# Start-up reworked: initial-state product in its own PSUM columns and added to the first step on VectorE, bias split moved to GpSimd, warm-up and load order changed

A Trainium2 kernel in raw Bass, reviewed for correctness before it was run.

## The reference

~~~python
import numpy as np
import jax
import jax.numpy as jnp
def _softmax(x, axis=-1):
    return jax.nn.softmax(x, axis=axis)
def _gelu(x):
    return jax.nn.gelu(x, approximate=True)
def _silu(x):
    return jax.nn.silu(x)
def _sigmoid(x):
    return jax.nn.sigmoid(x)
def _layernorm(x, axis=-1, eps=1e-05):
    m = jnp.mean(x, axis=axis, keepdims=True)
    v = jnp.var(x, axis=axis, keepdims=True)
    return (x - m) / jnp.sqrt(v + eps)
def _scatter_add(tgt, idx, src, axis=0):
    return tgt.at[idx].add(src)
def _segment_sum(src, seg, n):
    return jax.ops.segment_sum(src, seg, n)
kernel_name = 'mk_cond_resid_d2_seqx_r4_9b525d'
def setup_inputs(seed: int=0):
    np.random.seed(seed)
    _w = jnp.asarray
    def _rec_inputs():
        import jax
        import jax.numpy as jnp
        _rk = jax.random.key(seed)
        x = -0.000125 + 0.9999 * jax.random.normal(jax.random.fold_in(_rk, 1), (8, 256, 256), jnp.float32)
        _lenS = 256 - jax.random.randint(jax.random.fold_in(_rk, 7), (8,), 0, max(1, 256 // 4) + 1, jnp.int32)
        _lenS2 = 256 - jax.random.randint(jax.random.fold_in(_rk, 8), (8,), 0, max(1, 256 // 4) + 1, jnp.int32)
        cond_1024 = -0.00493535 + 1.00056 * jax.random.normal(jax.random.fold_in(_rk, 11), (8, 256), jnp.float32)
        return (x, cond_1024)
    x, cond_1024 = _rec_inputs()
    def _L0_cond_setup():
        import jax, jax.numpy as jnp
        import numpy as np
        def _lstm(x, h0, Wx, Wh, b):
            H = h0.shape[1]
            xW = jnp.einsum('ntd,dk->ntk', x, Wx) + b
            c0 = jnp.zeros_like(h0)
            def step(carry, xw_t):
                prev_h, prev_c = carry
                a = xw_t + prev_h @ Wh
                i = jax.nn.sigmoid(a[:, :H])
                f = jax.nn.sigmoid(a[:, H:2 * H])
                o = jax.nn.sigmoid(a[:, 2 * H:3 * H])
                g = jnp.tanh(a[:, 3 * H:])
                next_c = f * prev_c + i * g
                next_h = o * jnp.tanh(next_c)
                return ((next_h, next_c), next_h)
            _, hs = jax.lax.scan(step, (h0, c0), jnp.swapaxes(xW, 0, 1))
            return jnp.swapaxes(hs, 0, 1)
        key = jax.random.key(seed)
        k_x, k_h0, k_wx, k_wh = jax.random.split(key, 4)
        N, T, D, H = (64, 128, 256, 256)
        x = jax.random.normal(k_x, (N, T, D), dtype=jnp.float32)
        h0 = jax.random.normal(k_h0, (N, H), dtype=jnp.float32)
        Wx = jax.random.normal(k_wx, (D, 4 * H), dtype=jnp.float32) / jnp.sqrt(jnp.float32(D))
        Wh = jax.random.normal(k_wh, (H, 4 * H), dtype=jnp.float32) / jnp.sqrt(jnp.float32(H))
        b = jnp.zeros((4 * H,), dtype=jnp.float32)
        return {'x': x, 'h0': h0, 'Wx': Wx, 'Wh': Wh, 'b': b}
    _L0_cond_all = _L0_cond_setup()
    _L0_cond_in = {k: v for k, v in _L0_cond_all.items() if k in ('Wx', 'Wh', 'b')}
    del _L0_cond_all
    def _L1_cond_setup():
        import jax, jax.numpy as jnp
        import numpy as np
        IN_FEATURES = 256
        OUT_FEATURES = 256
        BATCH = 32
        SEQ = 256
        EPS = 1e-08
        key = jax.random.key(seed)
        k1, k2, k3 = jax.random.split(key, 3)
        Efou = jax.random.normal(k1, (BATCH, SEQ, IN_FEATURES), dtype=jnp.float32)
        y = jax.random.normal(k2, (BATCH, IN_FEATURES), dtype=jnp.float32)
        weight = jax.random.normal(k3, (IN_FEATURES, OUT_FEATURES), dtype=jnp.float32)
        return {'Efou': Efou, 'y': y, 'weight': weight}
    _L1_cond_all = _L1_cond_setup()
    _L1_cond_in = {k: v for k, v in _L1_cond_all.items() if k in ('weight',)}
    del _L1_cond_all
    return {'x': x, 'cond_1024': cond_1024, 'L0_cond_Wx': _L0_cond_in['Wx'], 'L0_cond_Wh': _L0_cond_in['Wh'], 'L0_cond_b': _L0_cond_in['b'], 'L1_cond_weight': _L1_cond_in['weight']}
def reference(x, cond_1024, L0_cond_Wx, L0_cond_Wh, L0_cond_b, L1_cond_weight):
    import jax
    import jax.numpy as jnp
    def _L0_cond_ref(x, h0, Wx, Wh, b):
        import jax, jax.numpy as jnp
        import numpy as np
        def _lstm(x, h0, Wx, Wh, b):
            H = h0.shape[1]
            xW = jnp.einsum('ntd,dk->ntk', x, Wx) + b
            c0 = jnp.zeros_like(h0)
            def step(carry, xw_t):
                prev_h, prev_c = carry
                a = xw_t + prev_h @ Wh
                i = jax.nn.sigmoid(a[:, :H])
                f = jax.nn.sigmoid(a[:, H:2 * H])
                o = jax.nn.sigmoid(a[:, 2 * H:3 * H])
                g = jnp.tanh(a[:, 3 * H:])
                next_c = f * prev_c + i * g
                next_h = o * jnp.tanh(next_c)
                return ((next_h, next_c), next_h)
            _, hs = jax.lax.scan(step, (h0, c0), jnp.swapaxes(xW, 0, 1))
            return jnp.swapaxes(hs, 0, 1)
        return _lstm(x, h0, Wx, Wh, b)
    def _L1_cond_ref(Efou, y, weight):
        import jax, jax.numpy as jnp
        import numpy as np
        IN_FEATURES = 256
        OUT_FEATURES = 256
        BATCH = 32
        SEQ = 256
        EPS = 1e-08
        scale = 1.0 / np.sqrt(np.float32(weight.shape[0]))
        ys = y * scale
        d = jax.lax.rsqrt(jnp.einsum('bi,io->bo', ys * ys, weight * weight) + EPS)
        out = jnp.einsum('bsi,io->bso', Efou * ys[:, None, :], weight) * d[:, None, :]
        return out
    x = x + _L0_cond_ref(x, cond_1024, L0_cond_Wx, L0_cond_Wh, L0_cond_b)
    x = x + _L1_cond_ref(x, cond_1024, L1_cond_weight)
    return x
_drawn_inputs = setup_inputs
def setup_inputs(seed=0):
    import zlib
    import numpy as np
    out = dict(_drawn_inputs(seed))
    spreads = {'L0_cond_b': (0.0, 0.1)}
    factors = {}
    for name, (base, spread) in spreads.items():
        noise = np.random.default_rng([zlib.crc32(name.encode()), seed]).standard_normal(out[name].shape)
        drawn = base * np.exp(spread * noise) if base else spread * noise
        out[name] = jnp.asarray(drawn.astype(out[name].dtype))
    for name, factor in factors.items():
        out[name] = (out[name] * factor).astype(out[name].dtype)
    return out
~~~

## The kernel before

This version passed the check below.

~~~python
import concourse.bass as bass
from concourse import mybir
from contextlib import ExitStack
F32 = mybir.dt.float32
F16 = mybir.dt.float16
BF16 = mybir.dt.bfloat16
I32 = mybir.dt.int32
ALU = mybir.AluOpType
ACT = mybir.ActivationFunctionType
AX = mybir.AxisListType
P = 128
BT = 16
GATES = 4
EPS = 1e-8
WIN = 4
L0 = 2
NEWTON = 4
WU = (7, 8, 6)
def lstm_modulated_residual(
    nc: bass.Bass,
    x: bass.AP,
    cond: bass.AP,
    Wx: bass.AP,
    Wh: bass.AP,
    b: bass.AP,
    W1: bass.AP,
    out: bass.AP,
):
    N, T, D = x.shape
    HID = D
    KC = D // P
    NB = T // BT
    G4 = GATES * HID
    assert N * BT == P and D == 2 * P and NB % 2 == 0 and NB >= 6
    HALVES = range(KC)
    IFO = 3 * HID
    ctx = ExitStack()
    with ctx:
        def sb(name, shape, dt=F32):
            return ctx.enter_context(nc.sbuf_tensor(name, shape, dt))
        def pb(name, shape, dt=F32):
            return ctx.enter_context(nc.psum_tensor(name, shape, dt))
        def sem(name):
            return ctx.enter_context(nc.semaphore(name))
        wx_sb = sb("wx_sb", [P, KC, G4])
        wh_sb = sb("wh_sb", [P, KC, G4])
        wh_hi = sb("wh_hi", [P, KC, G4], F16)
        wh_lo = sb("wh_lo", [P, KC, G4], F16)
        w1_sb = sb("w1_sb", [P, KC, D])
        w1_sq = sb("w1_sq", [P, KC, D])
        QUAD = 32
        ROWS = GATES * KC
        bias_rows = sb("bias_rows", [3 * QUAD, P])
        bias_rest = sb("bias_rest", [3 * QUAD, P])
        bias_parts = sb("bias_parts", [3 * QUAD, P], BF16)
        bias_sel = sb("bias_sel", [3 * QUAD, ROWS, P], BF16)
        warm = sb("warm", [P, 512], BF16)
        ident = sb("ident", [P, P])
        row_max = sb("row_max", [P, KC])
        all_max = sb("all_max", [P, KC])
        top = sb("top", [P, 1])
        max_pow2 = sb("max_pow2", [P, 1])
        scale_w = sb("scale_w", [P, 1])
        scale_ifo = sb("scale_ifo", [P, 1])
        scale_g = sb("scale_g", [P, 1])
        unscale = sb("unscale", [P, 1])
        cond_sb = sb("cond_sb", [N, D])
        condT = sb("condT", [P, KC, N])
        h0T = sb("h0T", [P, 2, KC, N])
        ys = sb("ys", [P, KC, N])
        ys_sq = sb("ys_sq", [P, KC, N])
        ys_rep = sb("ys_rep", [P, KC, BT, N])
        ys_sq_rep = sb("ys_sq_rep", [P, KC, BT, N])
        sq_sum = sb("sq_sum", [P, D])
        half_sum = sb("half_sum", [P, D])
        demod = sb("demod", [P, D])
        demod_sq = sb("demod_sq", [P, D])
        x_in = sb("x_in", [P, 2, D])
        XT = sb("XT", [P, 2, KC, BT, N])
        H_all = sb("H_all", [P, 2, KC, BT, N])
        XR = sb("XR", [P, KC, P])
        R = sb("R", [P, KC, P])
        Z = sb("Z", [P, KC, P])
        y_sb = sb("y_sb", [P, D])
        r_sb = sb("r_sb", [P, D])
        yd_sb = sb("yd_sb", [P, D])
        o_sb = sb("o_sb", [P, 2, D])
        tg = [[sb(f"tg{q}{h}", [P, 4, N]) for h in HALVES] for q in range(2)]
        to = [sb(f"to{q}", [P, KC, N]) for q in range(2)]
        uv = [[sb(f"uv{q}{h}", [P, 2, N]) for h in HALVES] for q in range(2)]
        tc = [[sb(f"tc{q}{h}", [P, N]) for h in HALVES] for q in range(2)]
        H_hi = [sb(f"H_hi{h}", [P, WIN, WIN, N], F16) for h in HALVES]
        H_lo = [sb(f"H_lo{h}", [P, WIN, WIN, N], F16) for h in HALVES]
        ifg_ps = [[pb(f"ifg_ps{q}{h}", [P, 4, BT, N]) for h in HALVES] for q in range(2)]
        o_ps = [pb(f"o_ps{q}", [P, 2 * KC, BT, N]) for q in range(2)]
        turn_ps = pb("turn_ps", [P, 512])
        xT_ps = turn_ps[:, 0:KC * P]
        r_ps = turn_ps[:, KC * P:2 * KC * P]
        y_ps = pb("y_ps", [P, 512])
        x_loaded = [sem(f"x_loaded{q}") for q in range(2)]
        wx_loaded = sem("wx_loaded")
        wh_loaded = [sem(f"wh_loaded{k}") for k in range(KC)]
        b_loaded = sem("b_loaded")
        w1_loaded = sem("w1_loaded")
        cond_loaded = sem("cond_loaded")
        out_stored = [sem(f"out_stored{q}") for q in range(2)]
        warm_set = sem("warm_set")
        bias_cleared = sem("bias_cleared")
        sel_zero = sem("sel_zero")
        sel_ready = sem("sel_ready")
        ident_zero = sem("ident_zero")
        ident_ready = sem("ident_ready")
        prep = sem("prep")
        max_ready = sem("max_ready")
        allmax_ready = sem("allmax_ready")
        unscale_ready = sem("unscale_ready")
        condT_ready = sem("condT_ready")
        ys_ready = sem("ys_ready")
        h0_ready = sem("h0_ready")
        wx_scaled = [sem(f"wx_scaled{k}") for k in range(KC)]
        bias_ready = sem("bias_ready")
        scale_ready = sem("scale_ready")
        hi_ready = sem("hi_ready")
        split_ready = sem("split_ready")
        c0_ready = sem("c0_ready")
        ysq_ready = sem("ysq_ready")
        norm_in = sem("norm_in")
        norm_sums = sem("norm_sums")
        sums_copied = sem("sums_copied")
        pool_prep = sem("pool_prep")
        gates_ready = [sem(f"gates_ready{h}") for h in HALVES]
        tg_ready = [sem(f"tg_ready{h}") for h in HALVES]
        o_summed = sem("o_summed")
        uv_ready = [sem(f"uv_ready{h}") for h in HALVES]
        c_ready = [sem(f"c_ready{h}") for h in HALVES]
        tc_ready = [sem(f"tc_ready{h}") for h in HALVES]
        hi_made = [sem(f"hi_made{h}") for h in HALVES]
        full_made = [sem(f"full_made{h}") for h in HALVES]
        lo_made = [sem(f"lo_made{h}") for h in HALVES]
        x_turned = sem("x_turned")
        XT_ready = sem("XT_ready")
        XR_ready = sem("XR_ready")
        R_ready = sem("R_ready")
        Z_ready = sem("Z_ready")
        l1_ready = sem("l1_ready")
        l1_copied = sem("l1_copied")
        yd_ready = sem("yd_ready")
        o_ready = sem("o_ready")
        x_rows = x.rearrange("s t d -> t s d")
        out_rows = out.rearrange("s t d -> t s d")
        w_view = "(k p) n -> p k n"
        XW_CHUNKS = GATES * 3
        block = ctx.enter_context(nc.Block())
        @block.sync
        def _(sp):
            def load_x(n, q):
                sp.dma_start(x_in[:, q, :], x_rows[bass.ds(n * BT, BT)]).then_inc(x_loaded[q], 16)
            def block_io(n, q, first=False, ahead=2):
                if ahead >= 2:
                    sp.wait_ge(x_turned, n + 1)
                    load_x(n + 2, q)
                if not first:
                    sp.wait_ge(o_ready, n)
                    sp.dma_start(out_rows[bass.ds((n - 1) * BT, BT)], o_sb[:, 1 - q, :]).then_inc(out_stored[1 - q], 16)
            for k in range(KC):
                sp.dma_start(wh_sb[:, k, :], Wh[k * P:(k + 1) * P, :]).then_inc(wh_loaded[k], 16)
            sp.dma_start(wx_sb[:], Wx.rearrange(w_view, p=P)).then_inc(wx_loaded, 16)
            load_x(1, 1)
            block_io(0, 0, first=True)
            block_io(1, 1)
            with sp.Fori(1, NB // 2 - 1) as j:
                block_io(2 * j, 0)
                block_io(2 * j + 1, 1)
            block_io(NB - 2, 0, ahead=1)
            block_io(NB - 1, 1, ahead=0)
            sp.wait_ge(o_ready, NB)
            sp.dma_start(out_rows[(NB - 1) * BT:], o_sb[:, 1, :]).then_inc(out_stored[1], 16)
            for q in range(2):
                sp.wait_ge(out_stored[q], 16 * NB // 2)
        @block.scalar
        def _(act):
            act.dma_start(cond_sb[:], cond).then_inc(cond_loaded, 16)
            act.dma_start(x_in[:, 0, :], x_rows[0:BT]).then_inc(x_loaded[0], 16)
            act.wait_ge(bias_cleared, 1)
            for i in range(3):
                act.dma_start(bias_rows[QUAD * i:QUAD * i + ROWS, :], b.rearrange("(r n) -> r n", n=P)).then_inc(b_loaded, 16)
            act.dma_start(w1_sb[:], W1.rearrange(w_view, p=P)).then_inc(w1_loaded, 16)
            def copy_xT(n, q, piece):
                w = KC * P // 4
                flat = XT[:, q].rearrange("p k t s -> p (k t s)")
                ins = nc.scalar.mul(flat[:, piece * w:(piece + 1) * w], xT_ps[:, piece * w:(piece + 1) * w], 2.0)
                if piece == 3:
                    ins.then_inc(XT_ready, 1)
            def copy_l1(piece):
                w = D // 4
                at = slice(piece % 4 * w, (piece % 4 + 1) * w)
                if piece < 4:
                    nc.scalar.copy(y_sb[:, at], y_ps[:, at])
                else:
                    ins = nc.scalar.mul(r_sb[:, at], r_ps[:, at], 0.5)
                    if piece == 7:
                        ins.then_inc(l1_copied, 1)
            def side(n, q, s, first=False, ahead=2):
                if first and s == 1:
                    act.wait_ge(norm_sums, 1)
                    nc.scalar.copy(sq_sum[:], y_ps[:, 0:D]).then_inc(sums_copied, 1)
                if not first and 7 <= s < 11:
                    if s == 7:
                        if not isinstance(n, int) or n > 1:
                            act.wait_ge(o_ready, n - 1)
                        act.wait_ge(l1_ready, n)
                    copy_l1(2 * (s - 7))
                    copy_l1(2 * (s - 7) + 1)
                if ahead >= 2 and 12 <= s < 14:
                    if s == 12:
                        act.wait_ge(XR_ready, n + 1)
                        act.wait_ge(x_turned, n + 3)
                    copy_xT(n + 2, q, 2 * (s - 12))
                    copy_xT(n + 2, q, 2 * (s - 12) + 1)
            def steps(n, q, **edge):
                for s in range(BT):
                    r = s % 2
                    for h in HALVES:
                        act.wait_ge(gates_ready[h], n * BT + s + 1)
                        nc.scalar.activation(tg[r][h][:, 0:3, :], ifg_ps[q][h][:, 0:3, s, :], ACT.Tanh,
                                             scale=unscale_reg).then_inc(tg_ready[h], 1)
                    act.wait_ge(o_summed, n * BT + s + 1)
                    nc.scalar.activation(to[r][:], o_ps[q][:, 0:KC, s, :], ACT.Tanh,
                                         scale=unscale_reg)
                    for h in HALVES:
                        act.wait_ge(c_ready[h], n * BT + s + 1)
                        nc.scalar.activation(tc[r][h][:], tg[1 - r][h][:, 3, :], ACT.Tanh,
                                             scale=0.5).then_inc(tc_ready[h], 1)
                    side(n, q, s, **edge)
            def first_x(n):
                act.wait_ge(x_turned, n + 1)
                for piece in range(4):
                    copy_xT(n, n, piece)
            first_x(0)
            act.wait_ge(wx_loaded, 16)
            act.wait_ge(scale_ready, 1)
            nc.scalar.mul(wx_sb[:, 0, 0:IFO], wx_sb[:, 0, 0:IFO], scale_ifo[:]).then_inc(wx_scaled[0], 1)
            nc.scalar.mul(wx_sb[:, 0, IFO:G4], wx_sb[:, 0, IFO:G4], scale_g[:]).then_inc(wx_scaled[0], 1)
            first_x(1)
            unscale_reg = ctx.enter_context(act.register("unscale_reg"))
            nc.scalar.reg_load(unscale_reg, unscale[0:1, 0:1].bitcast(I32))
            steps(0, 0, first=True)
            steps(1, 1)
            with act.Fori(1, NB // 2 - 1) as j:
                steps(2 * j, 0)
                steps(2 * j + 1, 1)
            steps(NB - 2, 0, ahead=1)
            steps(NB - 1, 1, ahead=0)
        @block.vector
        def _(dve):
            count = [0]
            def done(ins):
                count[0] += 1
                ins.then_inc(prep, 1)
                dve.wait_ge(prep, count[0])
            nc.vector.memset(warm[:], 0.0).then_inc(warm_set, 1)
            nc.vector.memset(bias_rows[:], 0.0).then_inc(bias_cleared, 1)
            for h in HALVES:
                nc.vector.memset(tg[0][h][:, 3, :], 0.0).then_inc(c0_ready, 1)
                for part in (H_hi, H_lo):
                    nc.vector.memset(part[h][:].rearrange("p w t s -> p (w t s)").bitcast(I32), 0).then_inc(c0_ready, 1)
            dve.wait_ge(condT_ready, 1)
            condT_ps = y_ps[:, 0:KC * N].rearrange("p (k s) -> p k s", k=KC)
            nc.vector.tensor_copy(condT[:], condT_ps)
            nc.vector.tensor_scalar(ys[:], condT_ps, float(D) ** -0.5, None, ALU.mult).then_inc(ys_ready, 1)
            dve.wait_ge(b_loaded, 48)
            done(nc.vector.tensor_copy(bias_parts[:], bias_rows[:]))
            done(nc.vector.tensor_tensor(bias_rest[:], bias_rows[:], bias_parts[:], ALU.subtract))
            second, third = slice(QUAD, 2 * QUAD), slice(2 * QUAD, 3 * QUAD)
            nc.vector.tensor_copy(bias_parts[second, :], bias_rest[second, :])
            done(nc.vector.tensor_copy(bias_parts[third, :], bias_rest[third, :]))
            done(nc.vector.tensor_tensor(bias_rest[third, :], bias_rest[third, :], bias_parts[third, :], ALU.subtract))
            done(nc.vector.tensor_copy(bias_parts[third, :], bias_rest[third, :]))
            for k in range(KC):
                dve.wait_ge(wh_loaded[k], 16)
                nc.vector.tensor_reduce(row_max[:, k:k + 1], wh_sb[:, k, :], AX.X, ALU.max,
                                        apply_absolute_value=True).then_inc(max_ready, 1)
            dve.wait_ge(allmax_ready, 1)
            done(nc.vector.tensor_reduce(top[:], all_max[:], AX.X, ALU.max))
            done(nc.vector.tensor_scalar(max_pow2[:].bitcast(I32), top[:].bitcast(I32), 0x7F800000, None, ALU.bitwise_and))
            done(nc.vector.tensor_scalar(unscale[:], max_pow2[:], 2.0 ** -30, 2.0 ** -14, ALU.max, ALU.mult))
            done(nc.vector.reciprocal(scale_w[:], unscale[:]))
            nc.vector.tensor_scalar(scale_ifo[:], scale_w[:], 0.25, None, ALU.mult)
            nc.vector.tensor_scalar(scale_g[:], scale_w[:], 0.5, None, ALU.mult).then_inc(scale_ready, 1)
            dve.wait_ge(scale_ready, 1)
            nc.vector.tensor_scalar(bias_parts[:], bias_parts[:], scale_w[0:3 * QUAD, :], None, ALU.mult).then_inc(bias_ready, 1)
            for v, scale in enumerate((scale_ifo, scale_g)):
                nc.vector.tensor_scalar(h0T[:, v], condT[:], scale[:], 2.0, ALU.mult, ALU.mult).then_inc(h0_ready, 1)
            dve.wait_ge(wx_loaded, 16)
            nc.vector.tensor_scalar(wx_sb[:, 1, 0:IFO], wx_sb[:, 1, 0:IFO], scale_ifo[:], None, ALU.mult).then_inc(wx_scaled[1], 1)
            nc.vector.tensor_scalar(wx_sb[:, 1, IFO:G4], wx_sb[:, 1, IFO:G4], scale_g[:], None, ALU.mult).then_inc(wx_scaled[1], 1)
            for cols, scale in ((slice(0, IFO), scale_ifo), (slice(IFO, G4), scale_g)):
                ins = nc.vector.tensor_scalar(wh_hi[:, :, cols], wh_sb[:, :, cols], scale[:], None, ALU.mult)
                ins.then_inc(hi_ready, 1)
            dve.wait_ge(hi_ready, 2)
            for cols, scale in ((slice(0, IFO), scale_ifo), (slice(IFO, G4), scale_g)):
                nc.vector.scalar_tensor_tensor(out=wh_lo[:, :, cols], in0=wh_sb[:, :, cols], scalar=scale[:],
                                               in1=wh_hi[:, :, cols], op0=ALU.mult,
                                               op1=ALU.subtract).then_inc(split_ready, 1)
            def cell(n, h, s):
                r = s % 2
                dve.wait_ge(tg_ready[h], n * BT + s + 1)
                nc.vector.scalar_tensor_tensor(out=uv[r][h][:], in0=tg[r][h][:, 0:2, :], scalar=1.0,
                                               in1=tg[r][h][:, 2:4, :], op0=ALU.add,
                                               op1=ALU.mult).then_inc(uv_ready[h], 1)
                dve.wait_ge(uv_ready[h], n * BT + s + 1)
                nc.vector.scalar_tensor_tensor(out=tg[1 - r][h][:, 3, :], in0=uv[r][h][:, 1, :], scalar=0.5,
                                               in1=uv[r][h][:, 0, :], op0=ALU.mult,
                                               op1=ALU.add).then_inc(c_ready[h], 1)
            def hidden_hi(n, h, s):
                r = s % 2
                dve.wait_ge(tc_ready[h], n * BT + s + 1)
                w = (s + 1) % WIN
                nc.vector.scalar_tensor_tensor(out=H_hi[h][:, w, w, :], in0=to[r][:, h, :], scalar=1.0, in1=tc[r][h][:],
                                               op0=ALU.add, op1=ALU.mult).then_inc(hi_made[h], 1)
            def hidden(n, q, h, s):
                r = s % 2
                nc.vector.scalar_tensor_tensor(out=H_all[:, q, h, s, :], in0=to[r][:, h, :], scalar=1.0, in1=tc[r][h][:],
                                               op0=ALU.add, op1=ALU.mult).then_inc(full_made[h], 1)
            def hidden_lo(n, q, h, s):
                w = (s + 1) % WIN
                dve.wait_ge(full_made[h], n * BT + s + 1)
                nc.vector.tensor_tensor(H_lo[h][:, w, w, :], H_all[:, q, h, s, :], H_hi[h][:, w, w, :],
                                        ALU.subtract).then_inc(lo_made[h], 1)
            def steps(n, q, first=False):
                for s in range(BT):
                    for h in HALVES:
                        cell(n, h, s)
                    if s == 0 and not first and not (isinstance(n, int) and n < 2):
                        dve.wait_ge(R_ready, n - 1)
                    hidden_hi(n, 0, s)
                    hidden(n, q, 0, s)
                    hidden_hi(n, 1, s)
                    hidden(n, q, 1, s)
                    hidden_lo(n, q, 0, s)
                    hidden_lo(n, q, 1, s)
            dve.wait_ge(c0_ready, 3 * KC)
            steps(0, 0, first=True)
            steps(1, 1)
            with dve.Fori(1, NB // 2 - 1) as j:
                steps(2 * j, 0)
                steps(2 * j + 1, 1)
            steps(NB - 2, 0)
            steps(NB - 1, 1)
            dve.wait_ge(XR_ready, NB)
            dve.wait_ge(l1_ready, NB - 1)
            for h in HALVES:
                dve.wait_ge(full_made[h], NB * BT)
            flat = "p k t s -> p (k t s)"
            Rf = R[:].rearrange("p k m -> p (k m)")
            nc.vector.tensor_tensor(Rf, H_all[:, 1].rearrange(flat), XR[:].rearrange("p k m -> p (k m)"),
                                    ALU.add).then_inc(R_ready, 1)
            dve.wait_ge(R_ready, NB)
            nc.vector.tensor_tensor(Z[:].rearrange("p k m -> p (k m)"), Rf, ys_rep[:].rearrange(flat),
                                    ALU.mult).then_inc(Z_ready, 1)
            dve.wait_ge(o_ready, NB - 1)
            dve.wait_ge(out_stored[1], 8 * (NB - 2))
            dve.wait_ge(l1_ready, NB)
            nc.vector.tensor_tensor(yd_sb[:], y_ps[:, 0:D], demod[:], ALU.mult).then_inc(yd_ready, 1)
            dve.wait_ge(yd_ready, NB)
            nc.vector.scalar_tensor_tensor(out=o_sb[:, 1, :], in0=r_ps, scalar=0.5, in1=yd_sb[:], op0=ALU.mult,
                                           op1=ALU.add).then_inc(o_ready, 1)
        @block.gpsimd
        def _(pool):
            nc.gpsimd.memset(ident[:], 0.0).then_inc(ident_zero, 1)
            pool.wait_ge(ident_zero, 1)
            nc.gpsimd.affine_select(out=ident[:], in_=ident[:], compare_op=ALU.not_equal, fill=1.0, base=0,
                                    pattern=[[-1, P]], channel_multiplier=1).then_inc(ident_ready, 1)
            nc.gpsimd.memset(bias_sel[:], 0.0).then_inc(sel_zero, 1)
            pool.wait_ge(sel_zero, 1)
            for g, (rows, factor) in enumerate((((0, 3 * KC), 0.5), ((3 * KC, ROWS), 1.0))):
                for i in range(3):
                    if i > 0:
                        pool.wait_ge(sel_ready, 3 * g + i)
                    part = bias_sel[:, rows[0]:rows[1], :]
                    nc.gpsimd.affine_select(out=part, in_=part, compare_op=ALU.not_equal, fill=factor,
                                            base=-QUAD * i - rows[0], pattern=[[-1, rows[1] - rows[0]], [0, P]],
                                            channel_multiplier=1).then_inc(sel_ready, 1)
            pool.wait_ge(max_ready, KC)
            nc.gpsimd.partition_all_reduce(all_max[:], row_max[:], P, bass.bass_isa.ReduceOp.max).then_inc(allmax_ready, 1)
            count = [0]
            def done(ins):
                count[0] += 1
                ins.then_inc(pool_prep, 1)
                pool.wait_ge(pool_prep, count[0])
            pool.wait_ge(ys_ready, 1)
            done(nc.gpsimd.tensor_tensor(ys_sq[:], ys[:], ys[:], ALU.mult))
            for k in range(KC):
                nc.gpsimd.tensor_copy(ys_sq_rep[:, k], ys_sq[:, k:k + 1, :].to_broadcast([P, BT, N])).then_inc(norm_in, 1)
            pool.wait_ge(w1_loaded, 16)
            nc.gpsimd.tensor_tensor(w1_sq[:], w1_sb[:], w1_sb[:], ALU.mult).then_inc(norm_in, 1)
            for k in range(KC):
                nc.gpsimd.tensor_scalar(ys_rep[:, k], ys[:, k:k + 1, :].to_broadcast([P, BT, N]), 0.5, None,
                                        ALU.mult).then_inc(ysq_ready, 1)
            def modulate(n, q):
                pool.wait_ge(XT_ready, n + 2)
                for h in HALVES:
                    pool.wait_ge(full_made[h], (n + 1) * BT)
                if not isinstance(n, int) or n > 0:
                    pool.wait_ge(l1_ready, n)
                flat = "p k t s -> p (k t s)"
                Rf = R[:].rearrange("p k m -> p (k m)")
                pool.wait_ge(XR_ready, n + 1)
                nc.gpsimd.tensor_tensor(Rf, H_all[:, q].rearrange(flat), XR[:].rearrange("p k m -> p (k m)"),
                                        ALU.add).then_inc(R_ready, 1)
                pool.wait_ge(R_ready, n + 1)
                nc.gpsimd.tensor_tensor(Z[:].rearrange("p k m -> p (k m)"), Rf, ys_rep[:].rearrange(flat),
                                        ALU.mult).then_inc(Z_ready, 1)
                keep_x(1 - q)
            def keep_x(q):
                nc.gpsimd.tensor_copy(XR[:].rearrange("p k m -> p (k m)"),
                                      XT[:, q].rearrange("p k t s -> p (k t s)")).then_inc(XR_ready, 1)
            def finish(n, q):
                pool.wait_ge(l1_copied, n + 1)
                nc.gpsimd.tensor_tensor(yd_sb[:], y_sb[:], demod[:], ALU.mult).then_inc(yd_ready, 1)
                pool.wait_ge(yd_ready, n + 1)
                if not isinstance(n, int) or n > 1:
                    pool.wait_ge(out_stored[q], 8 * (n - q))
                nc.gpsimd.tensor_tensor(o_sb[:, q, :], yd_sb[:], r_sb[:], ALU.add).then_inc(o_ready, 1)
            pool.wait_ge(XT_ready, 1)
            keep_x(0)
            pool.wait_ge(ysq_ready, 2)
            pool.wait_ge(sums_copied, 1)
            done(nc.gpsimd.tensor_scalar(sq_sum[:], sq_sum[:], EPS, None, ALU.add))
            nc.gpsimd.tensor_scalar(half_sum[:], sq_sum[:], 0.5, None, ALU.mult)
            done(nc.gpsimd.tensor_scalar(demod[:].bitcast(I32), sq_sum[:].bitcast(I32), -0.5, float(0x5F3759DF), ALU.mult, ALU.add))
            for _ in range(NEWTON):
                done(nc.gpsimd.tensor_tensor(demod_sq[:], demod[:], demod[:], ALU.mult))
                done(nc.gpsimd.tensor_tensor(demod_sq[:], demod_sq[:], half_sum[:], ALU.mult))
                done(nc.gpsimd.tensor_scalar(demod_sq[:], demod_sq[:], -1.0, 1.5, ALU.mult, ALU.add))
                done(nc.gpsimd.tensor_tensor(demod[:], demod[:], demod_sq[:], ALU.mult))
            for n in range(2):
                modulate(n, n)
                finish(n, n)
            with pool.Fori(1, NB // 2 - 1) as j:
                for q in range(2):
                    modulate(2 * j + q, q)
                    finish(2 * j + q, q)
            modulate(NB - 2, 0)
            finish(NB - 2, 0)
        @block.tensor
        def _(pe):
            def turn_x(n, q):
                pe.wait_ge(x_loaded[q], 8 * (n - q) + 16)
                for k in range(KC):
                    ins = nc.tensor.transpose(xT_ps[:, k * P:(k + 1) * P], x_in[:, q, k * P:(k + 1) * P], ident[:])
                ins.then_inc(x_turned, 1)
            def gate_at(q, h, gate):
                col = (0, 1, 3, 2)[gate] * HID + h * P
                to = ifg_ps[q][h][:, gate] if gate < 3 else o_ps[q][:, h]
                return to, slice(col, col + P)
            def opens_bank(h, gate):
                return gate == 0 or (gate == 3 and h == 0)
            def gates_from_x(q, piece, clear=True):
                h, rest = divmod(piece, GATES * KC)
                gate, k = divmod(rest, KC)
                to, cols = gate_at(q, h, gate)
                return nc.tensor.matmul(to.rearrange("p t s -> p (t s)"), wx_sb[:, k, cols],
                                 XT[:, q, k].rearrange("p t s -> p (t s)"),
                                 start=clear and k == 0 and opens_bank(h, gate), stop=True,
                                 skip_group_check=True)
            def gates_from_bias(q, piece, clear=False):
                h, gate = divmod(piece, GATES)
                to, _ = gate_at(q, h, gate)
                row = (0, 1, 3, 2)[gate] * KC + h
                nc.tensor.matmul(to.rearrange("p t s -> p (t s)"), bias_parts[:], bias_sel[:, row, :],
                                 start=clear and opens_bank(h, gate), stop=True, skip_group_check=True)
            def l1_product(k, half):
                cols = slice(half * P, (half + 1) * P)
                nc.tensor.matmul(y_ps[:, cols], Z[:, k], w1_sb[:, k, cols], start=(k == 0), stop=(k == KC - 1))
            def l1_turn():
                for k in range(KC):
                    ins = nc.tensor.transpose(r_ps[:, k * P:(k + 1) * P], R[:, k], ident[:])
                ins.then_inc(l1_ready, 1)
            XP = KC * GATES * KC
            def side(n, q, s, first=False, ahead=2):
                if ahead >= 1:
                    if s == 0:
                        pe.wait_ge(XT_ready, n + 2)
                    gates_from_x(1 - q, s)
                    if s >= BT // 2:
                        gates_from_bias(1 - q, s - BT // 2)
                if ahead >= 2 and s == 11:
                    if not first:
                        pe.wait_ge(l1_copied, n)
                    turn_x(n + 2, q)
                if not first:
                    if s == L0:
                        pe.wait_ge(Z_ready, n)
                    if L0 <= s < L0 + 4:
                        l1_product((s - L0) % 2, (s - L0) // 2)
                    if s == L0 + 4:
                        l1_turn()
            def recurrence(n, q, s):
                t = n * BT + s
                window = slice(s - s % WIN, s - s % WIN + WIN)
                def products(k, h, part, w, gates=range(3)):
                    for gate in gates:
                        to, cols = gate_at(q, h, gate)
                        ins = nc.tensor.matmul(to[:, window, :], w[:, k, cols], part[k][:, s % WIN],
                                               start=False, stop=True, skip_group_check=True)
                    return ins
                def hi_products(k, h):
                    products(k, h, H_hi, wh_hi)
                    products(k, h, H_hi, wh_lo)
                pe.wait_ge(hi_made[0], t)
                hi_products(0, 0)
                pe.wait_ge(tg_ready[1], t)
                hi_products(0, 1)
                pe.wait_ge(hi_made[1], t)
                hi_products(1, 0)
                pe.wait_ge(lo_made[0], t)
                products(0, 0, H_lo, wh_hi)
                pe.wait_ge(lo_made[1], t)
                products(1, 0, H_lo, wh_hi).then_inc(gates_ready[0], 1)
                products(0, 1, H_lo, wh_hi)
                hi_products(1, 1)
                products(1, 1, H_lo, wh_hi).then_inc(gates_ready[1], 1)
                for k in range(KC):
                    for part, w in ((H_hi, wh_hi), (H_hi, wh_lo), (H_lo, wh_hi)):
                        for h in HALVES:
                            ins = products(k, h, part, w, [3])
                ins.then_inc(o_summed, 1)
            def steps(n, q, **edge):
                for s in range(BT):
                    if s == 1 and edge.get("first"):
                        pe.wait_ge(split_ready, 2)
                    if s > 0 or not edge.get("first"):
                        recurrence(n, q, s)
                    side(n, q, s, **edge)
            def from_h0(h, gate):
                to, cols = gate_at(0, h, gate)
                for k in range(KC):
                    nc.tensor.matmul(to[:, 0, :], wh_sb[:, k, cols], h0T[:, gate == 2, k], start=False, stop=True,
                                     skip_group_check=True)
            def warm_up(times):
                for _ in range(times):
                    nc.tensor.matmul(o_ps[1].rearrange("p a t s -> p (a t s)")[:], warm[:, 0:P], warm[:], start=True, stop=True)
            pe.wait_ge(warm_set, 1)
            warm_up(WU[0])
            pe.wait_ge(ident_ready, 1)
            pe.wait_ge(cond_loaded, 16)
            for k in range(KC):
                ins = nc.tensor.transpose(y_ps[:, k * N:(k + 1) * N], cond_sb[:, k * P:(k + 1) * P], ident[0:N, 0:N])
            ins.then_inc(condT_ready, 1)
            turn_x(0, 0)
            warm_up(WU[1])
            pe.wait_ge(XT_ready, 1)
            turn_x(1, 1)
            warm_up(WU[2])
            pe.wait_ge(sel_ready, 6)
            pe.wait_ge(bias_ready, 1)
            for row in range(ROWS):
                gates_from_bias(0, row, clear=True)
            pe.wait_ge(h0_ready, 2)
            for gate in range(GATES):
                for h in HALVES:
                    from_h0(h, gate)
            for k in range(KC):
                for gate in range(GATES):
                    pe.wait_ge(wx_scaled[k], 2)
                    for h in HALVES:
                        ins = gates_from_x(0, (GATES * h + gate) * KC + k, clear=False)
                        if k == KC - 1 and gate == 2:
                            ins.then_inc(gates_ready[h], 1)
            ins.then_inc(o_summed, 1)
            pe.wait_ge(norm_in, 3)
            for k in range(KC):
                ins = nc.tensor.matmul(y_ps[:, 0:D], ys_sq_rep[:, k].rearrange("p t s -> p (t s)"), w1_sq[:, k],
                                       start=(k == 0), stop=(k == KC - 1))
            ins.then_inc(norm_sums, 1)
            steps(0, 0, first=True)
            steps(1, 1)
            with pe.Fori(1, NB // 2 - 1) as j:
                steps(2 * j, 0)
                steps(2 * j + 1, 1)
            steps(NB - 2, 0, ahead=1)
            steps(NB - 1, 1, ahead=0)
            pe.wait_ge(Z_ready, NB)
            pe.wait_ge(l1_copied, NB - 1)
            for half in range(2):
                for k in range(KC):
                    l1_product(k, half)
            l1_turn()
_INS = ['x', 'cond_1024', 'L0_cond_Wx', 'L0_cond_Wh', 'L0_cond_b', 'L1_cond_weight']
_OUTS = [((8, 256, 256), 'float32')]
def kernel(**inputs):
    import numpy as _np
    import concourse.bacc as _bacc
    from concourse import mybir as _mybir
    from concourse.bass_utils import run_bass_kernel_spmd as _run
    nc = _bacc.Bacc("TRN2", target_bir_lowering=False, num_devices=1)
    arrays, args = {}, []
    for name in _INS:
        a = _np.ascontiguousarray(inputs[name])
        arrays[f"in_{name}_dram"] = a
        args.append(nc.dram_tensor(f"in_{name}_dram", a.shape, _mybir.dt.from_np(a.dtype), kind="ExternalInput").ap())
    for i, (shape, dtype) in enumerate(_OUTS):
        dt = _mybir.dt.from_np(_np.dtype(dtype))
        args.append(nc.dram_tensor(f"out_{i}_dram", shape, dt, kind="ExternalOutput").ap())
    lstm_modulated_residual(nc, *args)
    r = _run(nc, [arrays], core_ids=[0])
    got = tuple(r.results[0][f"out_{i}_dram"] for i in range(len(_OUTS)))
    return got[0]
~~~

## The change

The change shortens the path to the first LSTM step. The initial-state product now uses unscaled `h0T` and `wh_sb`, so it can run as soon as each half of Wh lands, before the weight maximum is known. Its result sits in spare columns of `y_ps`, is scaled into `h0_gates`, and is added to the x and bias sums in `first_gates`, which ScalarE reads for step 0. The bias split moves from VectorE to GpSimd, its load moves to the sync queue, and the warm-up matmuls are spread between the new products.

~~~diff
--- before.py
+++ after.py
@@ -14,9 +14,9 @@
 EPS = 1e-8
 WIN = 4
 L0 = 2
 NEWTON = 4
-WU = (7, 8, 6)
+WU = (7, 2, 1, 1)
 def lstm_modulated_residual(
     nc: bass.Bass,
     x: bass.AP,
     cond: bass.AP,
@@ -64,10 +64,11 @@
         scale_ifo = sb("scale_ifo", [P, 1])
         scale_g = sb("scale_g", [P, 1])
         unscale = sb("unscale", [P, 1])
         cond_sb = sb("cond_sb", [N, D])
-        condT = sb("condT", [P, KC, N])
         h0T = sb("h0T", [P, 2, KC, N])
+        first_gates = sb("first_gates", [P, KC, GATES, N])
+        h0_gates = sb("h0_gates", [P, KC, GATES, N])
         ys = sb("ys", [P, KC, N])
         ys_sq = sb("ys_sq", [P, KC, N])
         ys_rep = sb("ys_rep", [P, KC, BT, N])
         ys_sq_rep = sb("ys_sq_rep", [P, KC, BT, N])
@@ -96,8 +97,10 @@
         turn_ps = pb("turn_ps", [P, 512])
         xT_ps = turn_ps[:, 0:KC * P]
         r_ps = turn_ps[:, KC * P:2 * KC * P]
         y_ps = pb("y_ps", [P, 512])
+        condT_ps = y_ps[:, 0:KC * N].rearrange("p (k s) -> p k s", k=KC)
+        h0_ps = y_ps[:, D:D + KC * GATES * N].rearrange("p (h g s) -> p h g s", h=KC, g=GATES)
         x_loaded = [sem(f"x_loaded{q}") for q in range(2)]
         wx_loaded = sem("wx_loaded")
         wh_loaded = [sem(f"wh_loaded{k}") for k in range(KC)]
         b_loaded = sem("b_loaded")
@@ -116,8 +119,11 @@
         unscale_ready = sem("unscale_ready")
         condT_ready = sem("condT_ready")
         ys_ready = sem("ys_ready")
         h0_ready = sem("h0_ready")
+        h0_summed = sem("h0_summed")
+        h0_scaled = sem("h0_scaled")
+        first_summed = sem("first_summed")
         wx_scaled = [sem(f"wx_scaled{k}") for k in range(KC)]
         bias_ready = sem("bias_ready")
         scale_ready = sem("scale_ready")
         hi_ready = sem("hi_ready")
@@ -163,8 +169,11 @@
                     sp.wait_ge(o_ready, n)
                     sp.dma_start(out_rows[bass.ds((n - 1) * BT, BT)], o_sb[:, 1 - q, :]).then_inc(out_stored[1 - q], 16)
             for k in range(KC):
                 sp.dma_start(wh_sb[:, k, :], Wh[k * P:(k + 1) * P, :]).then_inc(wh_loaded[k], 16)
+            sp.wait_ge(bias_cleared, 1)
+            for i in range(3):
+                sp.dma_start(bias_rows[QUAD * i:QUAD * i + ROWS, :], b.rearrange("(r n) -> r n", n=P)).then_inc(b_loaded, 16)
             sp.dma_start(wx_sb[:], Wx.rearrange(w_view, p=P)).then_inc(wx_loaded, 16)
             load_x(1, 1)
             block_io(0, 0, first=True)
             block_io(1, 1)
@@ -180,11 +189,8 @@
         @block.scalar
         def _(act):
             act.dma_start(cond_sb[:], cond).then_inc(cond_loaded, 16)
             act.dma_start(x_in[:, 0, :], x_rows[0:BT]).then_inc(x_loaded[0], 16)
-            act.wait_ge(bias_cleared, 1)
-            for i in range(3):
-                act.dma_start(bias_rows[QUAD * i:QUAD * i + ROWS, :], b.rearrange("(r n) -> r n", n=P)).then_inc(b_loaded, 16)
             act.dma_start(w1_sb[:], W1.rearrange(w_view, p=P)).then_inc(w1_loaded, 16)
             def copy_xT(n, q, piece):
                 w = KC * P // 4
                 flat = XT[:, q].rearrange("p k t s -> p (k t s)")
@@ -219,14 +225,17 @@
                     copy_xT(n + 2, q, 2 * (s - 12) + 1)
             def steps(n, q, **edge):
                 for s in range(BT):
                     r = s % 2
+                    very_first = edge.get("first") and s == 0
                     for h in HALVES:
                         act.wait_ge(gates_ready[h], n * BT + s + 1)
-                        nc.scalar.activation(tg[r][h][:, 0:3, :], ifg_ps[q][h][:, 0:3, s, :], ACT.Tanh,
+                        gates = first_gates[:, h, 0:3] if very_first else ifg_ps[q][h][:, 0:3, s, :]
+                        nc.scalar.activation(tg[r][h][:, 0:3, :], gates, ACT.Tanh,
                                              scale=unscale_reg).then_inc(tg_ready[h], 1)
                     act.wait_ge(o_summed, n * BT + s + 1)
-                    nc.scalar.activation(to[r][:], o_ps[q][:, 0:KC, s, :], ACT.Tanh,
+                    gates = first_gates[:, :, 3] if very_first else o_ps[q][:, 0:KC, s, :]
+                    nc.scalar.activation(to[r][:], gates, ACT.Tanh,
                                          scale=unscale_reg)
                     for h in HALVES:
                         act.wait_ge(c_ready[h], n * BT + s + 1)
                         nc.scalar.activation(tc[r][h][:], tg[1 - r][h][:, 3, :], ACT.Tanh,
@@ -264,19 +273,11 @@
                 nc.vector.memset(tg[0][h][:, 3, :], 0.0).then_inc(c0_ready, 1)
                 for part in (H_hi, H_lo):
                     nc.vector.memset(part[h][:].rearrange("p w t s -> p (w t s)").bitcast(I32), 0).then_inc(c0_ready, 1)
             dve.wait_ge(condT_ready, 1)
-            condT_ps = y_ps[:, 0:KC * N].rearrange("p (k s) -> p k s", k=KC)
-            nc.vector.tensor_copy(condT[:], condT_ps)
             nc.vector.tensor_scalar(ys[:], condT_ps, float(D) ** -0.5, None, ALU.mult).then_inc(ys_ready, 1)
-            dve.wait_ge(b_loaded, 48)
-            done(nc.vector.tensor_copy(bias_parts[:], bias_rows[:]))
-            done(nc.vector.tensor_tensor(bias_rest[:], bias_rows[:], bias_parts[:], ALU.subtract))
-            second, third = slice(QUAD, 2 * QUAD), slice(2 * QUAD, 3 * QUAD)
-            nc.vector.tensor_copy(bias_parts[second, :], bias_rest[second, :])
-            done(nc.vector.tensor_copy(bias_parts[third, :], bias_rest[third, :]))
-            done(nc.vector.tensor_tensor(bias_rest[third, :], bias_rest[third, :], bias_parts[third, :], ALU.subtract))
-            done(nc.vector.tensor_copy(bias_parts[third, :], bias_rest[third, :]))
+            for v, factor in enumerate((0.5, 1.0)):
+                nc.vector.tensor_scalar(h0T[:, v], condT_ps, factor, None, ALU.mult).then_inc(h0_ready, 1)
             for k in range(KC):
                 dve.wait_ge(wh_loaded[k], 16)
                 nc.vector.tensor_reduce(row_max[:, k:k + 1], wh_sb[:, k, :], AX.X, ALU.max,
                                         apply_absolute_value=True).then_inc(max_ready, 1)
@@ -287,22 +288,29 @@
             done(nc.vector.reciprocal(scale_w[:], unscale[:]))
             nc.vector.tensor_scalar(scale_ifo[:], scale_w[:], 0.25, None, ALU.mult)
             nc.vector.tensor_scalar(scale_g[:], scale_w[:], 0.5, None, ALU.mult).then_inc(scale_ready, 1)
             dve.wait_ge(scale_ready, 1)
-            nc.vector.tensor_scalar(bias_parts[:], bias_parts[:], scale_w[0:3 * QUAD, :], None, ALU.mult).then_inc(bias_ready, 1)
-            for v, scale in enumerate((scale_ifo, scale_g)):
-                nc.vector.tensor_scalar(h0T[:, v], condT[:], scale[:], 2.0, ALU.mult, ALU.mult).then_inc(h0_ready, 1)
             dve.wait_ge(wx_loaded, 16)
             nc.vector.tensor_scalar(wx_sb[:, 1, 0:IFO], wx_sb[:, 1, 0:IFO], scale_ifo[:], None, ALU.mult).then_inc(wx_scaled[1], 1)
             nc.vector.tensor_scalar(wx_sb[:, 1, IFO:G4], wx_sb[:, 1, IFO:G4], scale_g[:], None, ALU.mult).then_inc(wx_scaled[1], 1)
             for cols, scale in ((slice(0, IFO), scale_ifo), (slice(IFO, G4), scale_g)):
                 ins = nc.vector.tensor_scalar(wh_hi[:, :, cols], wh_sb[:, :, cols], scale[:], None, ALU.mult)
                 ins.then_inc(hi_ready, 1)
+            dve.wait_ge(h0_summed, 1)
+            nc.vector.tensor_scalar(h0_gates[:], h0_ps, scale_w[:], None, ALU.mult).then_inc(h0_scaled, 1)
+            dve.wait_ge(h0_scaled, 1)
             dve.wait_ge(hi_ready, 2)
             for cols, scale in ((slice(0, IFO), scale_ifo), (slice(IFO, G4), scale_g)):
                 nc.vector.scalar_tensor_tensor(out=wh_lo[:, :, cols], in0=wh_sb[:, :, cols], scalar=scale[:],
                                                in1=wh_hi[:, :, cols], op0=ALU.mult,
                                                op1=ALU.subtract).then_inc(split_ready, 1)
+            for h in HALVES:
+                dve.wait_ge(first_summed, h + 1)
+                nc.vector.tensor_tensor(first_gates[:, h, 0:3], h0_gates[:, h, 0:3], ifg_ps[0][h][:, 0:3, 0, :],
+                                        ALU.add).then_inc(gates_ready[h], 1)
+            dve.wait_ge(first_summed, 3)
+            nc.vector.tensor_tensor(first_gates[:, :, 3], h0_gates[:, :, 3], o_ps[0][:, 0:KC, 0, :],
+                                    ALU.add).then_inc(o_summed, 1)
             def cell(n, h, s):
                 r = s % 2
                 dve.wait_ge(tg_ready[h], n * BT + s + 1)
                 nc.vector.scalar_tensor_tensor(out=uv[r][h][:], in0=tg[r][h][:, 0:2, :], scalar=1.0,
@@ -387,8 +395,18 @@
             def done(ins):
                 count[0] += 1
                 ins.then_inc(pool_prep, 1)
                 pool.wait_ge(pool_prep, count[0])
+            pool.wait_ge(b_loaded, 48)
+            done(nc.gpsimd.tensor_copy(bias_parts[:], bias_rows[:]))
+            done(nc.gpsimd.tensor_tensor(bias_rest[:], bias_rows[:], bias_parts[:], ALU.subtract))
+            second, third = slice(QUAD, 2 * QUAD), slice(2 * QUAD, 3 * QUAD)
+            nc.gpsimd.tensor_copy(bias_parts[second, :], bias_rest[second, :])
+            done(nc.gpsimd.tensor_copy(bias_parts[third, :], bias_rest[third, :]))
+            done(nc.gpsimd.tensor_tensor(bias_rest[third, :], bias_rest[third, :], bias_parts[third, :], ALU.subtract))
+            done(nc.gpsimd.tensor_copy(bias_parts[third, :], bias_rest[third, :]))
+            pool.wait_ge(scale_ready, 1)
+            nc.gpsimd.tensor_scalar(bias_parts[:], bias_parts[:], scale_w[0:3 * QUAD, :], None, ALU.mult).then_inc(bias_ready, 1)
             pool.wait_ge(ys_ready, 1)
             done(nc.gpsimd.tensor_tensor(ys_sq[:], ys[:], ys[:], ALU.mult))
             for k in range(KC):
                 nc.gpsimd.tensor_copy(ys_sq_rep[:, k], ys_sq[:, k:k + 1, :].to_broadcast([P, BT, N])).then_inc(norm_in, 1)
@@ -455,22 +473,22 @@
                 to = ifg_ps[q][h][:, gate] if gate < 3 else o_ps[q][:, h]
                 return to, slice(col, col + P)
             def opens_bank(h, gate):
                 return gate == 0 or (gate == 3 and h == 0)
-            def gates_from_x(q, piece, clear=True):
+            def gates_from_x(q, piece):
                 h, rest = divmod(piece, GATES * KC)
                 gate, k = divmod(rest, KC)
                 to, cols = gate_at(q, h, gate)
                 return nc.tensor.matmul(to.rearrange("p t s -> p (t s)"), wx_sb[:, k, cols],
                                  XT[:, q, k].rearrange("p t s -> p (t s)"),
-                                 start=clear and k == 0 and opens_bank(h, gate), stop=True,
+                                 start=k == 0 and opens_bank(h, gate), stop=True,
                                  skip_group_check=True)
-            def gates_from_bias(q, piece, clear=False):
+            def gates_from_bias(q, piece):
                 h, gate = divmod(piece, GATES)
                 to, _ = gate_at(q, h, gate)
                 row = (0, 1, 3, 2)[gate] * KC + h
-                nc.tensor.matmul(to.rearrange("p t s -> p (t s)"), bias_parts[:], bias_sel[:, row, :],
-                                 start=clear and opens_bank(h, gate), stop=True, skip_group_check=True)
+                return nc.tensor.matmul(to.rearrange("p t s -> p (t s)"), bias_parts[:], bias_sel[:, row, :],
+                                 start=False, stop=True, skip_group_check=True)
             def l1_product(k, half):
                 cols = slice(half * P, (half + 1) * P)
                 nc.tensor.matmul(y_ps[:, cols], Z[:, k], w1_sb[:, k, cols], start=(k == 0), stop=(k == KC - 1))
             def l1_turn():
@@ -532,13 +550,12 @@
                         pe.wait_ge(split_ready, 2)
                     if s > 0 or not edge.get("first"):
                         recurrence(n, q, s)
                     side(n, q, s, **edge)
-            def from_h0(h, gate):
-                to, cols = gate_at(0, h, gate)
-                for k in range(KC):
-                    nc.tensor.matmul(to[:, 0, :], wh_sb[:, k, cols], h0T[:, gate == 2, k], start=False, stop=True,
-                                     skip_group_check=True)
+            def from_h0(h, gate, k):
+                _, cols = gate_at(0, h, gate)
+                return nc.tensor.matmul(h0_ps[:, h, gate], wh_sb[:, k, cols], h0T[:, gate == 2, k],
+                                 start=(k == 0 and h == 0 and gate == 0), stop=True, skip_group_check=True)
             def warm_up(times):
                 for _ in range(times):
                     nc.tensor.matmul(o_ps[1].rearrange("p a t s -> p (a t s)")[:], warm[:, 0:P], warm[:], start=True, stop=True)
             pe.wait_ge(warm_set, 1)
@@ -547,30 +564,38 @@
             pe.wait_ge(cond_loaded, 16)
             for k in range(KC):
                 ins = nc.tensor.transpose(y_ps[:, k * N:(k + 1) * N], cond_sb[:, k * P:(k + 1) * P], ident[0:N, 0:N])
             ins.then_inc(condT_ready, 1)
-            turn_x(0, 0)
             warm_up(WU[1])
+            pe.wait_ge(h0_ready, 2)
+            for k in range(KC):
+                pe.wait_ge(wh_loaded[k], 16)
+                for h in HALVES:
+                    for gate in range(GATES):
+                        ins = from_h0(h, gate, k)
+                    if k == KC - 1 and h == KC - 1:
+                        ins.then_inc(h0_summed, 1)
+                    warm_up(WU[2])
+                if k == 0:
+                    turn_x(0, 0)
             pe.wait_ge(XT_ready, 1)
             turn_x(1, 1)
-            warm_up(WU[2])
+            warm_up(WU[3])
+            for gate in range(GATES):
+                pe.wait_ge(wx_scaled[0], 2 if gate == 2 else 1)
+                for h in HALVES:
+                    gates_from_x(0, (GATES * h + gate) * KC)
+            pe.wait_ge(wx_scaled[1], 2)
             pe.wait_ge(sel_ready, 6)
             pe.wait_ge(bias_ready, 1)
-            for row in range(ROWS):
-                gates_from_bias(0, row, clear=True)
-            pe.wait_ge(h0_ready, 2)
-            for gate in range(GATES):
-                for h in HALVES:
-                    from_h0(h, gate)
-            for k in range(KC):
-                for gate in range(GATES):
-                    pe.wait_ge(wx_scaled[k], 2)
-                    for h in HALVES:
-                        ins = gates_from_x(0, (GATES * h + gate) * KC + k, clear=False)
-                        if k == KC - 1 and gate == 2:
-                            ins.then_inc(gates_ready[h], 1)
-            ins.then_inc(o_summed, 1)
+            for gates in ([(0, 0), (0, 1), (0, 2)], [(1, 0), (1, 1), (1, 2)], [(0, 3), (1, 3)]):
+                for h, gate in gates:
+                    gates_from_x(0, (GATES * h + gate) * KC + 1)
+                for h, gate in gates:
+                    ins = gates_from_bias(0, GATES * h + gate)
+                ins.then_inc(first_summed, 1)
             pe.wait_ge(norm_in, 3)
+            pe.wait_ge(h0_scaled, 1)
             for k in range(KC):
                 ins = nc.tensor.matmul(y_ps[:, 0:D], ys_sq_rep[:, k].rearrange("p t s -> p (t s)"), w1_sq[:, k],
                                        start=(k == 0), stop=(k == KC - 1))
             ins.then_inc(norm_sums, 1)
~~~

## The check

The check is the build for the chip, then a run in the instruction-level simulator with its race detector on. The run must end, and the outputs must be finite and agree with the reference within bounds. The ways it can end:

A. it passes
B. a data race: two accesses to the same memory (SBUF, PSUM or DRAM) that nothing orders, a PSUM bank conflict among them
C. a semaphore race: a wait that different increments can meet, or an increment or clear that is not ordered with a wait and can change what the wait sees
D. deadlock or hang: instructions wait on each other for ever, whether the build finds the cycle, the simulator stops, or the run times out
E. NaN or inf turns up in an output or on the way
F. wrong values: finite, but they differ from the reference by more than the check allows
G. a read of memory that was never written or still holds another tile's data, or an access out of bounds
H. the build refuses the kernel: no space, an operand or instruction that the hardware rules do not allow, or a check of the builder such as low-precision accumulation
I. the chip stops the program with an error

## The review, before the run

**`y_ps` bank, the busiest sharing.**
- The transposes fill columns 0:16. VectorE reads them three times: `ys`, then `h0T` twice.
- PE's first `from_h0` clears this bank's written-bits only after `pe.wait_ge(h0_ready, 2)`. VectorE runs in order, so the `ys` read is also finished.
- `h0_ps` is columns 256:320, which is 2·4·8 = 64 values. Only k=0, h=0, gate=0 has `start`. The other seven k=0 products find clear bits and overwrite, and k=1 adds.
- What runs between the products goes to `o_ps[1]` (`warm_up`) or `turn_ps` (`turn_x`), so no other `start` hits this bank.
- VectorE reads `h0_ps` after `h0_summed`. The norm matmul, the next writer, waits on `h0_scaled`.

**Gate banks for block 0.**
- The k=0 x products now open the banks: gate 0 for each `ifg_ps[0][h]`, and gate 3 with h=0 for `o_ps[0]`. In the issue order each opener is the first write to its bank.
- The k=1 and bias products add, and `first_summed` counts 1, 2, 3 in the order VectorE waits.
- While VectorE reads one finished bank, PE is in a later bank of the three groups, then `y_ps`, then `ifg_ps[1][0]` in `side` at s=0.
- PE returns to `ifg_ps[0][0]` only after `pe.wait_ge(hi_made[0], t)` with t=1. That sits behind ScalarE's wait on `o_summed`, so all reads of `ifg_ps[0][0]` and `o_ps[0]` are done. `ifg_ps[0][1]` is further guarded by `tg_ready[1]`.

**Semaphores with two producers.** `gates_ready[h]` and `o_summed` get their first count from VectorE and the rest from PE. PE's first increment follows its waits for `hi_made` = 1. VectorE issues those increments after its `first_gates` adds, and they follow ScalarE's step-0 waits. Totals are unchanged. The earlier version already did this with `R_ready` and `o_ready`.

**`wx_scaled[0]` waits of 1 and 2.** Gates 0, 1 and 3 use columns 0:768, the first ScalarE multiply. Gate 2 uses 768:1024 and waits for 2. The part still being written is disjoint from the part being read.

**Bias on GpSimd, the place that deserves the least trust.**
- The copy into `bias_parts[second, :]` carries no increment. The next copy does and is waited on, and completion on one engine is in order. `half_sum` already relied on this.
- The later read of partitions 32–63 comes behind that waited copy.
- The zeroed rows reach GpSimd through `bias_cleared`, the sync queue's DMAs and `b_loaded` = 48, and also through `max_ready`.
- `scale_w` is fp32 and complete before `scale_ready`. No operand is in PSUM. The mixed fp32/bf16 subtract and the [96, 1] pointer scalar are new on this engine, leaving a small build risk.

**Deadlock.**
- VectorE reaches `scale_ready` needing only `condT_ready`, `wh_loaded` and `allmax_ready`. GpSimd issues the all-reduce before it waits on `scale_ready`.
- PE waits on neither `first_gates` nor `split_ready` before it emits `first_summed` and the norm sums.
- `h0_scaled` needs `h0_summed`, which PE emits earlier. `turn_x(0, 0)` needs only the x load. No cycle is found.

**Shapes and reads.**
- `first_gates[:, h, 0:3]` is [128, 3, 8] and `first_gates[:, :, 3]` is [128, 2, 8]; both match their PSUM partners.
- Each add has one PSUM input. ScalarE's reads of the first three gates are disjoint from the later strided write of gate 3.
- `very_first` is true only for block 0, step 0. All of `h0_gates` is written before use.

**Numerics.**
- The old `h0T` factor was scale_w·0.25·2 = 0.5·scale_w for i, f, o and 1·scale_w for g. Now 0.5 or 1.0 goes before the product and scale_w after it.
- scale_w is a power of two, so this is equivalent apart from summation order.
- Gate order (i, f, g, o) agrees in `gate_at`, `h0_ps` and the adds.
- Column s=0 of the gate banks no longer holds the h0 term, but step 0 reads only `first_gates`. Later window matmuls add zeros there.

Chances: A 88%, B 4%, C 2%, D 1%, E 1%, F 1%, G 1%, H 2%, I 0%.

Forecast: A.

## The result

The version passed the check.

## An earlier try

An earlier version of this change failed with a data race:

~~~text
PsumBankConflict: PSUM bank conflict (core 0): PE WRITE(y_ps) and the earlier DVE READ(y_ps) both use PSUM bank 7, partitions 0-31, and nothing orders them: the earlier instruction is DVE instruction #11 and engine PE is only synchronized with DVE instructions through #10. Two engines may not access one 2048-byte PSUM bank within the same 32-partition quadrant at the same time, reads included and whether or not their bytes overlap (here partitions 0-127 on DVE and 0-127 on PE): the bank is one single-ported RAM per partition and the hardware does not arbitrate. On trn2 the NEFF runs to completion and NRT reports TRAINIUM_NC_ERROR_TYPE_PSUM_COLLISION (NRT_EXEC_COMPLETED_WITH_ERR, code 1004), a colliding read can return corrupted data and a colliding Activation or DVE write is mostly dropped; measured for every pairing of a PE write, an Activation read or write and a DVE read or write in one block, clean across quadrants and across banks. Order the two with a semaphore wait, or put them on different banks. (neuron-cc's scheduler fences such pairs, in a pass concourse does not run; Tile serializes the accesses to each PSUM bank.)
[cut]
~~~

From that version to this one:

~~~diff
--- before.py
+++ after.py
@@ -274,9 +274,9 @@
                 for part in (H_hi, H_lo):
                     nc.vector.memset(part[h][:].rearrange("p w t s -> p (w t s)").bitcast(I32), 0).then_inc(c0_ready, 1)
             dve.wait_ge(condT_ready, 1)
+            nc.vector.tensor_scalar(ys[:], condT_ps, float(D) ** -0.5, None, ALU.mult).then_inc(ys_ready, 1)
             for v, factor in enumerate((0.5, 1.0)):
                 nc.vector.tensor_scalar(h0T[:, v], condT_ps, factor, None, ALU.mult).then_inc(h0_ready, 1)
-            nc.vector.tensor_scalar(ys[:], condT_ps, float(D) ** -0.5, None, ALU.mult).then_inc(ys_ready, 1)
             for k in range(KC):
                 dve.wait_ge(wh_loaded[k], 16)
                 nc.vector.tensor_reduce(row_max[:, k:k + 1], wh_sb[:, k, :], AX.X, ALU.max,
~~~

## Which parts matter

Each of these was run through the same check:

- the change without its part at lines 391 to 467 (from `pool.wait_ge(ys_ready, 1)`) of the kernel before: deadlocked ("DeadlockException: Deadlock detected! / simulate(): machine quiescent with 67 timeline(s) still parked — deadlock: /   core 0 I-1307: parked on SemWait { wait: SyncWait { sync_type: semaphore, id: 125, ant_name: Some("first_summed"), wait_mode: sem_ge_imm, wait_value: Some(1), wait_reg: None }, receive_overhead_ns: 7 }")

## Why

**`y_ps`, where the earlier try failed.** VectorE reads the transposed condition out of `y_ps` three times, and PE then opens the same bank with the first `from_h0`. PE's only guard against those reads is `pe.wait_ge(h0_ready, 2)`.

In the version that passed, the `ys` read is issued first and the two `h0T` reads follow, each with `.then_inc(h0_ready, 1)`. The second increment belongs to the last of the three reads, so a count of 2 covers them all.

The earlier try issued `ys` last. Its increment goes to `ys_ready`, which PE does not wait for. The tool reports that "the earlier instruction is DVE instruction #11 and engine PE is only synchronized with DVE instructions through #10". Counting from one and leaving out waits, there are eight memsets, so the two `h0T` writes are #9 and #10 and `ys` is #11. The message does not name the PE instruction. By the code it is the first `from_h0`, the first PE write to `y_ps` after that wait.

Disjoint columns would not have helped: VectorE reads columns 0:16 and the product goes to 256:320, but the rule is per bank and quadrant.

**The other end of the same bank.** VectorE reads `h0_ps` only after `dve.wait_ge(h0_summed, 1)`. PE next writes the bank with the norm product, after `pe.wait_ge(h0_scaled, 1)`. Dropping that wait would leave the same kind of unordered pair (not run).

**Accumulation inside `h0_ps`.** Only one product has `start=(k == 0 and h == 0 and gate == 0)`. By the PSUM page of the Trainium skill, such a matmul clears the written-bits of the whole bank. If all eight k=0 products carried it, only the last one's columns would keep set bits, and seven k=1 products would overwrite their k=0 halves (not run).

**The bias split on GpSimd.** In PE's code `pe.wait_ge(bias_ready, 1)` stands before every increment of `first_summed`. VectorE's `dve.wait_ge(first_summed, h + 1)` stands before its `first_gates` adds. The change removes VectorE's increment of `bias_ready` and adds one in the GpSimd block.

The run without the part from `pool.wait_ge(ys_ready, 1)` deadlocked, with an instruction parked on `first_summed` at value 1. That part contains the only remaining increment of `bias_ready`. By the code PE stops at `bias_ready`, and VectorE then waits on PE. The printed line shows only one of the 67 parked timelines, so PE's position is read from the code.

With the part in place no cycle forms. GpSimd issues the all-reduce before it waits for `scale_ready`, and VectorE reaches `scale_ready` without waiting on `first_summed`.

**Two producers for `gates_ready` and `o_summed`.** VectorE gives each its first count. PE's first increment comes at step 1, behind `pe.wait_ge(hi_made[0], t)` and `pe.wait_ge(hi_made[1], t)` with t=1. VectorE makes those counts after its adds and after ScalarE's step-0 `tc_ready`, so the first wait cannot be met by a PE increment. Keeping a PE increment at the old place as well would have let ScalarE read `first_gates` early (not run).

**`wx_sb` scaled in place.** PE waits `2 if gate == 2 else 1`. Gate 2 uses columns 768:1024, which ScalarE's second multiply writes. A wait of 1 there would race with it (not run).

**Numbers.** The factor was 0.25·2 for i, f, o and 0.5·2 for g, times `scale_w`. It is now 0.5 or 1.0 before the product and `scale_w` after. `scale_w` comes from an exponent mask, so it is a power of two.

**Not settled.** No run isolates the accumulation flags, the `h0_scaled` wait or the `wx_scaled` counts. Nothing shown measures whether the start became faster.

## On a chip

No chip run is shown. At least two of the orderings in the changed code rest on completion within one engine: `h0_ready` standing for the earlier `ys` read, and the copy into `bias_parts[second, :]` standing behind the copy that follows it. The GPSIMD reference page of the Trainium skill warns that consecutive Pool instructions are no barrier between the Q7 cores; by that page an instruction completes only when all eight cores are done, and a core starts the next one when it has finished its share, so the waited copy covers the one before it, which should make this safe but was not run on silicon.

## The review in hindsight

The forecast was right. The step that decided it is in the `y_ps` section: "VectorE reads them three times: `ys`, then `h0T` twice", followed by "VectorE runs in order, so the `ys` read is also finished". That is exactly the property the earlier try lacked. The review tied the count of 2 to the last of the three reads instead of only checking that a wait exists.

The deadlock section noted that VectorE reaches `scale_ready` from `condT_ready`, `wh_loaded` and `allmax_ready`, and that GpSimd issues the all-reduce before waiting on `scale_ready`. That rules out the cycle the new bias path could have made.

One gap is real but small. The review named the bias split as the place of least trust, found its ordering sound and left a small build risk over dtypes and the pointer scalar. It did not say that the new `bias_ready` increment is now the only one, though the run with that part left out hung. The code shows it: the old VectorE increment is a removed line, and PE's wait remains. The order inside the `y_ps` reads, where one moved line had decided an earlier outcome, was checked and rightly found safe; the review gave a data race 4%, its largest single chance of failure.

## What to carry to other kernels

When one semaphore stands for several reads of a PSUM bank, check that its last increment sits on the last of those reads in the engine's order, or on a later compute instruction of that engine, and that the waiter asks for that count; a read issued after it is not covered by that semaphore, even if it touches other columns. When a producer moves to another engine, look up each wait on its semaphore and confirm that an increment still exists and can be reached before the waiter's own outputs are needed. When new results are parked in spare columns of a shared bank, list every writer and reader of the bank and the wait between each pair of engines.
